# A change to a kernel

A Trainium2 kernel in Tile. Each change is traced through the code before it is run; then its result is given, and at the end why.

## The inputs

From the reference program:

~~~python
kernel_name = 'mk_conv_seq_d2_conv_nchw512_64207e'
def setup_inputs(seed: int = 0):
    np.random.seed(seed)
    _w = jnp.asarray
    def _rec_inputs():
        import jax
        import jax.numpy as jnp
        _gk = jax.random.key(seed)
        x = -0.0002928 + 1 * jax.random.normal(jax.random.fold_in(_gk, 1), (8, 512, 32, 32), jnp.float32)
        return x
    x = _rec_inputs()
    def _L0_conv_setup():
        import jax, jax.numpy as jnp
        import numpy as np
        GROUPS = 8
        N_HEADS = 8
        EPS = 1e-05
        key = jax.random.key(seed)
        ks = jax.random.split(key, 3)
        B, C, H, W = (8, 512, 32, 32)
        x = jax.random.normal(ks[0], (B, C, H, W), dtype=jnp.float32)
        qkv_w = jax.random.normal(ks[1], (3 * C, C), dtype=jnp.float32) * (1.0 / np.sqrt(C))
        proj_w = jax.random.normal(ks[2], (C, C), dtype=jnp.float32) * (1.0 / np.sqrt(C))
        return {'x': x, 'norm_gamma': jnp.ones((C,), jnp.float32), 'norm_beta': jnp.zeros((C,), jnp.float32), 'qkv_w': qkv_w, 'qkv_b': jnp.zeros((3 * C,), jnp.float32), 'proj_w': proj_w, 'proj_b': jnp.zeros((C,), jnp.float32)}
    _L0_conv_all = _L0_conv_setup()
    _L0_conv_in = {k: v for k, v in _L0_conv_all.items() if k in ('norm_gamma', 'norm_beta', 'qkv_w', 'qkv_b', 'proj_w', 'proj_b', )}
    del _L0_conv_all
    def _L1_conv_setup():
        import jax, jax.numpy as jnp
        import numpy as np
        EPS = 1e-05
        GROUPS = 8
        NUM_HEADS = 8
        def _group_norm(x, w, b):
            B, C, H, W = x.shape
            xg = x.reshape(B, GROUPS, -1)
            mean = xg.mean(axis=-1, keepdims=True)
            var = xg.var(axis=-1, keepdims=True)
            xn = ((xg - mean) * jax.lax.rsqrt(var + EPS)).reshape(B, C, H, W)
            return xn * w[None, :, None, None] + b[None, :, None, None]
        key = jax.random.key(seed)
        ks = jax.random.split(key, 6)
        C = 512
        s = 1.0 / np.sqrt(C)
        return {'x': jax.random.normal(ks[0], (8, C, 32, 32), dtype=jnp.float32), 'gn_w': jnp.ones((C,), jnp.float32), 'gn_b': jnp.zeros((C,), jnp.float32), 'wq': jax.random.normal(ks[1], (C, C), jnp.float32) * s, 'bq': jnp.zeros((C,), jnp.float32), 'wk': jax.random.normal(ks[2], (C, C), jnp.float32) * s, 'bk': jnp.zeros((C,), jnp.float32), 'wv': jax.random.normal(ks[3], (C, C), jnp.float32) * s, 'bv': jnp.zeros((C,), jnp.float32), 'wp': jax.random.normal(ks[4], (C, C), jnp.float32) * s, 'bp': jnp.zeros((C,), jnp.float32)}
    _L1_conv_all = _L1_conv_setup()
    _L1_conv_in = {k: v for k, v in _L1_conv_all.items() if k in ('gn_w', 'gn_b', 'wq', 'bq', 'wk', 'bk', 'wv', 'bv', 'wp', 'bp', )}
    del _L1_conv_all
    return {
        "x": x,
        "L0_conv_norm_gamma": _L0_conv_in["norm_gamma"],
        "L0_conv_norm_beta": _L0_conv_in["norm_beta"],
        "L0_conv_qkv_w": _L0_conv_in["qkv_w"],
        "L0_conv_qkv_b": _L0_conv_in["qkv_b"],
        "L0_conv_proj_w": _L0_conv_in["proj_w"],
        "L0_conv_proj_b": _L0_conv_in["proj_b"],
        "L1_conv_gn_w": _L1_conv_in["gn_w"],
        "L1_conv_gn_b": _L1_conv_in["gn_b"],
        "L1_conv_wq": _L1_conv_in["wq"],
        "L1_conv_bq": _L1_conv_in["bq"],
        "L1_conv_wk": _L1_conv_in["wk"],
        "L1_conv_bk": _L1_conv_in["bk"],
        "L1_conv_wv": _L1_conv_in["wv"],
        "L1_conv_bv": _L1_conv_in["bv"],
        "L1_conv_wp": _L1_conv_in["wp"],
        "L1_conv_bp": _L1_conv_in["bp"],
    }
~~~

## The kernel

This version passes the check below. Parts that the changes do not touch are left out, as marked.

~~~python
from collections import deque
from contextlib import ExitStack
import concourse.bass as bass
import concourse.tile as tile
from concourse import mybir
from concourse._compat import with_exitstack
from concourse.masks import make_identity
F32 = mybir.dt.float32
BF16 = mybir.dt.bfloat16
I32 = mybir.dt.int32
AF = mybir.ActivationFunctionType
ALU = mybir.AluOpType
# ... lines 13 to 16 left out
P = 128
B, C, H, W = 8, 512, 32, 32
S = H * W
NH = 8
HD = C // NH
# ... lines 22 to 24 left out
NC = C // P
NT = S // P
HALF = S // 2
# ... lines 28 to 31 left out
LEAD = 2
RP = 32
NQ = P // RP
CH = C // 2
A11, S3, A12, A22, S1, S2, S4 = range(7)
NW = 7
K, V, Q, O = range(4)
FACTOR = {1: A11, 2: A12, 3: S4, 4: A22, 5: S1, 6: S2, 7: S3}
ORDER = (1, 5, 6, 2, 7, 3, 4)
OUTER = (1, 2, 6, 5, 7, 3, 4)
LAST_ORDER = (1, 5, 6, 7, 2, 3, 4)
# ... lines 43 to 48 stand in the diff
        return self.vec_sb[:, at : at + 1]
def make_constants(nc, const, env, vecs):
    env.vec_sb = const.tile([P, 2 * NVEC], F32, name="vec_sb")
    env.load_vecs = lambda: nc.sync.dma_start(env.vec_sb, vecs)
    gsize = C // GROUPS
    env.blk = const.tile([P, P], F32, name="blk")
    nc.gpsimd.memset(env.blk, 0.0)
    for g in range(P // gsize):
        sl = slice(g * gsize, (g + 1) * gsize)
# ... lines 58 to 64 left out
):
    nc = tc.nc
    xpool = ctx.enter_context(tc.tile_pool(name="xpool", bufs=2))
    acts = ctx.enter_context(tc.tile_pool(name="acts", bufs=1))
    epool = ctx.enter_context(tc.tile_pool(name="epool", bufs=LEAD + 4))
    apool = ctx.enter_context(tc.tile_pool(name="apool", bufs=2))
    small = ctx.enter_context(tc.tile_pool(name="small", bufs=2))
    dram = ctx.enter_context(tc.tile_pool(name="dram", bufs=2, space=DRAM))
    ring = ctx.enter_context(tc.tile_pool(name="ring", bufs=RING))
    wdram = ctx.enter_context(tc.tile_pool(name="wdram", bufs=1, space=DRAM))
    ps, turns = {}, [0]
# ... lines 76 to 82 left out
    jobs = [(b0 + i, layer) for b0 in range(0, B, 2) for layer in range(2) for i in range(2)]
    xs = {}
    todo = []
    clock = [0.0]
    def later(delay, fn):
        todo.append((clock[0] + delay, fn))
    def advance(us):
        clock[0] += us
        due = sorted((t for t in todo if t[0] <= clock[0]), key=lambda t: t[0])
        for t in due:
            todo.remove(t)
            t[1]()
    def banks(half, use):
        if half in ps:
            ps.pop(half)[0].__exit__(None, None, None)
        turns[0] += 1
        guard = tc.tile_pool(
            name=f"ps{half}_{turns[0]}", bufs=2 if use == "two" else 1, space=PSUM,
            side=("left", "right")[half], reuse_waits="tile",
        )
        ps[half] = (guard, guard.__enter__())
# ... lines 104 to 106 left out
        return ps[half][1].tile([P, HALF], F32, tag=tag, name=name)
    def raw_block(layer, which, i, j):
        if which == O:
            w, at = wp[layer], 0
        else:
            w, at = wqkv[layer], {Q: 0, K: C, V: 2 * C}[which]
# ... lines 113 to 119 left out
    def factor(w, part):
# ... lines 121 to 124 left out
        elif part == 2:
# ... lines 126 to 128 left out
    def store_factors(w, layer, which):
        keep = wdram.tile([P, NW, 2, CH], F32, name=f"keep_{which}_{layer}")
        if (which, layer) == (O, 1):
            nc.sync.dma_start(keep, w)
        else:
            for s in (slice(S1, NW), slice(S3, S3 + 1)):
                nc.sync.dma_start(keep[:, s], w[:, s])
        factors[which, layer] = keep
    plan, held, raw = deque(), {}, set()
    def fetch():
        if not plan or len(held) == RING:
            return
        key = plan.popleft()
        n, which, o = key
        layer = jobs[n][1]
        w = ring.tile([P, NW, P], F32, tag="w", name=f"w_{which}_{n}_{o}")
        held[key] = w
        if (which, layer, o) in deep:
            nc.sync.dma_start(w, deep[which, layer, o])
        else:
            if o in BLOCK:
                src = raw_block(layer, which, *BLOCK[o])
# ... lines 151 to 157 stand in the diff
            return
        raw.discard(key)
        n, which, o = key
        w = held[key]
        for part in range(4):
            factor(w, part)
        keep = wdram.tile([P, NW, P], F32, name=f"deep_{which}_{jobs[n][1]}_{o}")
        deep[which, jobs[n][1], o] = keep
        later(1.0, lambda: nc.sync.dma_start(keep, w))
    def used(key):
        del held[key]
        later(2.5, fetch)
    def wide(w):
        return w.rearrange("p a b -> p (a b)")[:, : 2 * CH].rearrange("p (cc o) -> p cc o", cc=2)
    def x_tile(b):
        xs[b] = xpool.tile([P, NC, S], F32, tag="x", name=f"x_{b}")
        return xs[b]
    def load_x(b):
        for cc in range(NC):
            nc.sync.dma_start(xs[b][:, cc, :], x[b, cc * P : (cc + 1) * P, :])
    class Norm:
        def __init__(self, n):
            b, layer = jobs[n]
            self.n, self.b, self.layer = n, b, layer
            self.stats = small.tile([P, NC, 2, 6], F32, tag="stats", name=f"stats_{n}", bufs=1)
# ... lines 183 to 194 left out
        def sums(self, cc):
# ... lines 196 to 247 left out
        def apply(self, cc, cols=slice(0, S), scalar=True):
            to_, x, one = xn[0][:, cc, cols], xs[self.b][:, cc, cols], slice(cc, cc + 1)
# ... lines 250 to 257 left out
        def by_products(self, c, half, tag):
            dev = small.tile([P, 1], F32, tag="dev", name=f"dev_{c}", bufs=2)
            one = slice(c, c + 1)
            mean, mul, off = self.mr[:, one, 0], self.mul[:, one], self.off[:, one]
            box = []
            def averages():
                box.append(bank(half, tag, f"pm_{c}")[:, :1])
                nc.tensor.matmul(box[0], env.blk, self.mv[:, one, 0], start=True, stop=True)
            def deviation():
                pm = box.pop()
                nc.vector.tensor_sub(dev, self.mv[:, one, 0], pm)
                nc.vector.scalar_tensor_tensor(
                    dev, dev, dev, self.mv[:, one, 1], ALU.mult, ALU.add
                )
                nc.vector.tensor_scalar(mean, pm, -1.0, None, ALU.mult)
            def variance():
                box.append(bank(half, tag, f"pvar_{c}")[:, :1])
                nc.tensor.matmul(box[0], env.blk, dev, start=True, stop=True)
            def power():
                nc.vector.tensor_scalar(dev, box.pop(), EPS, None, ALU.add)
                nc.gpsimd.tensor_tensor(dev, dev, env.neg_half[:, one], ALU.pow)
            def scales():
                nc.vector.tensor_mul(mul, dev, env.vec(self.layer, GAMMA, c))
                nc.vector.scalar_tensor_tensor(
                    off, mean, mul, env.vec(self.layer, BETA, c), ALU.mult, ALU.add
                )
            return averages, deviation, variance, power, scales
    def norm_steps(n):
        norm = Norm(n)
        def place():
# ... lines 288 to 296 stand in the diff
            reads.append(lambda: (norm.by_count(), norm.gather()))
            return reads, [norm.groups, factors] + [lambda cc=cc: norm.apply(cc) for cc in range(NC)]
        reads = [lambda cc=cc, sh=sh: norm.stat(cc, sh) for cc in range(NC) for sh in range(2)]
        reads.append(norm.gather)
        steps = [norm.groups, factors] + [lambda cc=cc: norm.apply(cc) for cc in range(NC)]
        return reads, steps
    xn, tx, to = [None], [None], [None]
    qt, kt, vt = [None], [None], [None]
    def combine(src, t, part):
        b11, b12 = src[:, 0:2, :HALF], src[:, 0:2, HALF:]
        b21, b22 = src[:, 2:4, :HALF], src[:, 2:4, HALF:]
        if part == 0:
            nc.vector.tensor_sub(t[:, 0], b12, b11)
        elif part == 1:
            nc.vector.tensor_sub(t[:, 1], b22, t[:, 0])
        elif part == 2:
# ... lines 313 to 315 left out
    def right(src, t, o):
# ... lines 317 to 319 left out
        cols = slice(0, HALF) if o in (1, 2) else slice(HALF, S)
        return src[:, rows : rows + 2, cols]
    def inner_sums(part, direct):
        if direct:
# ... lines 324 to 327 left out
            def at(c):
                return d[:, c].rearrange("p (j t) e -> p j t e", j=2)
        else:
# ... lines 331 to 334 left out
            def at(c):
# ... lines 336 to 362 left out
    def half_phase(n, which, group, order):
        steps = []
        begins.clear()
        for i in range(2):
            by = {b: bank(i, b, f"{b}_{which}_{n}_{i}") for b in ("zyuv", "uvzy")[i]}
            product, put5, put, begin = group(i)
            steps.append(chain(product, put5, put, *(by[b] for b in "zyuv")))
            at = {1: by["z"], 5: by["v"], 2: by["y"]}
            begins.append(lambda o, begin=begin, at=at: begin(o, at[o]))
        thunks = []
        for o in order:
            key = (n, which, o)
# ... lines 375 to 385 left out
    def v_phase(n, order, first=None):
        vt[0] = acts.tile([P, NT, C], F32, tag="v", name=f"v_{n}")
        dst, src = vt[0], xn[0]
        def group(i):
            s5 = epool.tile([P, 2, HALF], F32, tag="e", name=f"s5_{n}_{i}")[:, 0, :]
            begun = []
            def one(o, ps, ti, cc, start):
                w = first[:, FACTOR[o]] if first is not None else wide(held[n, V, o])
                t0 = (2 * i + ti) * P
                nc.tensor.matmul(
# ... lines 396 to 398 left out
                    skip_group_check=True,
# ... lines 400 to 408 left out
            def tokens(ps):
                return ps.rearrange("p (t c) -> p t c", t=2)
            def put(oh, sh, ps):
                t0 = sh * NT // 2 + 2 * i
                to_ = dst[:, t0 : t0 + 2, oh * CH : (oh + 1) * CH]
                if sh == 0:
                    nc.scalar.copy(to_, tokens(ps))
                else:
                    nc.vector.tensor_add(to_, tokens(ps), tokens(s5))
# ... lines 418 to 429 left out
    class OutputSums:
        def __init__(self, n):
            self.n, self.src, self.at = n, qt[0], {}
        def steps(self, c):
            def first():
                n = self.n
                if c == 2:
                    t = to[0][:, 3].rearrange("p a (b e) -> p (a b) e", b=2)
                    slots = [t[:, i, :] for i in range(4)]
                elif c == 3:
                    slots = []
                    for i in range(2):
                        t = apool.tile([P, HALF], F32, tag="px", name=f"os_{n}_{c}_{i}")
                        slots += [t[:, :QT], t[:, QT:]]
                else:
                    if c == 4:
                        t = apool.tile([P, 2, HALF], F32, tag="rb", name=f"os_{n}_{c}", bufs=1)
                    else:
                        t = apool.tile([P, 2, HALF], F32, tag="acc", name=f"os_{n}_{c}")
                    t = t.rearrange("p a (b e) -> p (a b) e", b=2)
                    slots = [t[:, i, :] for i in range(4)]
                self.at[c] = slots
                self.pair = sums_of_four(right(self.src, to[0], OUTER[c]), slots)
                self.pair[0]()
# ... lines 454 to 486 stand in the diff
                    d = deep_t[0][:, :, {5: 0, 6: 1, 4: 2}[o], :]
                else:
                    d = deep_x[0][:, :, {1: 0, 7: 1, 2: 2, 3: 3}[o], :]
                sums = [d[:, i, :] for i in range(4)]
            moving = {
                1: r[:, 0, :QT], 2: r[:, 1, :QT], 3: r[:, 1, QT:],
                5: sums[0], 6: sums[1], 7: sums[2], 4: sums[3],
            }
            lhs = held[m, which, o]
            def bias(oo):
                if o in (1, 6, 7):
                    return None
                oc = oo if o == 2 else 2 + oo
                if which == O:
                    return (
                        out_step[:, layer, oo : oo + 1] if o == 3
                        else out_bias[:, layer, oc : oc + 1]
                    )
                if o == 3:
# ... lines 506 to 516 stand in the diff
                    if b is None:
                        nc.scalar.copy(to_, ps)
                    else:
                        nc.scalar.activation(to_, ps, AF.Identity, bias=b)
                elif ends and oo == 1:
                    nc.scalar.activation(to_, ps, AF.Identity, bias=b)
                    nc.vector.tensor_add(to_, to_, s5)
                elif b is None:
                    nc.vector.tensor_add(to_, ps, s5)
                else:
                    nc.vector.scalar_tensor_tensor(to_, ps, b, s5, ALU.add, ALU.add)
            return chain(product, lambda ps: nc.scalar.copy(s5, ps), put, z, y, u, w)
        def end(c):
            which, o = chains[c]
            m = job(which)
            used((m, which, o))
            def p(k):
# ... lines 534 to 539 stand in the diff
                def more(oh, sh, part, moved=False):
                    cols = slice(sh * HALF, (sh + 1) * HALF)
                    to_ = xt[:, 2 * oh : 2 * oh + 2, cols]
                    def go():
                        if moved:
                            nc.gpsimd.dma_start(to_, p(part), accum_op=ALU.add)
                        else:
                            nc.vector.tensor_add(to_, to_, p(part))
                        parts[oh, sh] -= 1
                        waiting[oh, sh] -= 1
                        if layer == 1 and parts[oh, sh] == 0:
                            rows = slice(oh * CH, (oh + 1) * CH)
                            later(8.0 if moved else 2.0, lambda: nc.sync.dma_start(
                                out[b, rows, cols].rearrange("(c p) s -> p c s", p=P), to_
                            ))
                    waiting[oh, sh] += 1
                    if not moved:
                        outer.append(go)
                    elif waiting[oh, sh] == 1:
                        go()
                    else:
                        outer.append(go)
                        free.append(go)
                if o == 1:
                    more(0, 0, 1, m > 0)
                elif o == 2:
                    more(0, 0, 2, True)
                elif o == 6:
                    add(p(6), p(6), p(1))
                    more(0, 1, 6)
                elif o == 5:
                    more(0, 1, 5)
                    more(1, 1, 5, m in (0, 2))
                elif o == 7:
                    add(p(7), p(7), p(6))
                    more(1, 0, 7)
                    more(1, 1, 7)
                elif o == 3:
                    more(0, 1, 3, True)
# ... lines 579 to 610 stand in the diff
                        outer.popleft()()
                        while outer and outer[0] in free:
                            outer.popleft()()
                    elif extra and extra[0][0] <= c:
                        extra.popleft()[1]()
                if j == 6:
                    end(c)
# ... lines 618 to 624 stand in the diff
        at = sorted((7 * c + 2 * j, c, j) for c in range(len(chains)) for j in range(7))
        at = [(c, j) for _, c, j in at]
        c = len(chains) - 1
# ... lines 628 to 634 stand in the diff
        return w
    def last_right(sh, o):
        at = slice(sh * QT, (sh + 1) * QT)
        if o in (4, 5, 6):
            return tx[0][:, {5: 0, 6: 1, 4: 2}[o], :, at]
        rows = 0 if o in (1, 7) else 2
        cols = 2 * sh + (0 if o in (1, 2) else 1)
        return qt[0][:, rows : rows + 2, cols * QT : (cols + 1) * QT]
    def last_sums(sh):
        def start():
            if sh == 0:
                tx[0] = acts.tile([P, 3, 2, HALF], F32, tag="t", name="t_last")
# ... lines 647 to 654 left out
    def last_proj(n, w, sh):
        b, layer = jobs[n]
        xt = xs[b]
        by = {t: bank(sh, t, f"{t}_last_{sh}") for t in ("zyuv", "uvzy")[sh]}
        z, y, u, w5 = (by[t] for t in "zyuv")
        def product(o, ps, start):
            r = last_right(sh, o)
            for oc in range(2):
                for cc in range(2):
                    nc.tensor.matmul(
# ... lines 665 to 667 left out
                        skip_group_check=True,
                    )
        def quarter(oh, ph):
            p0 = sh * HALF + ph * QT
            return xt[:, 2 * oh : 2 * oh + 2, p0 : p0 + QT]
# ... lines 673 to 677 left out
        def put(oh, ph, ps):
            to_ = quarter(oh, ph)
            for a in range(2):
                oc = 2 * oh + a
                nc.vector.scalar_tensor_tensor(
                    to_[:, a], chunks(ps)[:, a], out_bias[:, layer, oc : oc + 1], to_[:, a],
                    ALU.add, ALU.add,
                )
                nc.sync.dma_start(
                    out[b, oc * P : (oc + 1) * P, sh * HALF + ph * QT : sh * HALF + (ph + 1) * QT],
                    to_[:, a],
                )
# ... lines 690 to 693 left out
    class Attention:
# ... lines 695 to 702 left out
        def scores(self, i, tag="sc"):
            n, q, k = self.n, self.q, self.k
            groups, steps, es = self.groups, self.steps, self.es
            g, kc = steps[i]
            hp, sh = groups[g]
            sc = two_banks(tag, f"sc_{n}_{i}")
            for h in range(2):
                for j in range(2):
                    r = slice(j * HD, (j + 1) * HD)
                    k0 = kc * P + h * HD
                    nc.tensor.matmul(
                        sc[h * HD : (h + 1) * HD, j, :], k[r, hp, k0 : k0 + HD],
                        q[r, hp, sh * HALF : (sh + 1) * HALF], start=True, stop=True,
                    )
            e = epool.tile([P, 2, HALF], F32, tag="e", name=f"e_{n}_{i}")
            nc.scalar.activation(e, sc, AF.Exp, scale=SCALE)
            es[i] = e
            if i > 2:
                self.add(i)
        def add(self, i):
            g, kc = self.steps[i]
            acc, e = self.acc, self.es[i]
            if kc == 1:
                acc[g] = apool.tile([P, 2, HALF], F32, tag="acc", name=f"acc_{self.n}_{g}")
                nc.vector.tensor_add(acc[g], self.es[i - 1], e)
            elif kc > 1:
                nc.vector.tensor_add(acc[g], acc[g], e)
        def values(self, i):
            n, v = self.n, self.v
            groups, steps, es, po = self.groups, self.steps, self.es, self.po
# ... lines 733 to 745 left out
        def finish(self, g):
            n, q, m = self.n, self.q, g % 2
            hp, sh = self.groups[g]
            to_ = q[:, hp, sh * HALF : (sh + 1) * HALF]
# ... lines 750 to 771 left out
            def gather():
                for i in range(1, NQ):
                    src, to_ = r[i * RP : (i + 1) * RP, 0], r[first, i]
# ... lines 775 to 778 left out
            def invert():
# ... lines 780 to 782 left out
                box.append(apool.tile([P, 2, HALF], F32, tag="rb", name=f"rb_{n}_{g}", bufs=1))
# ... lines 784 to 788 left out
                else:
                    rt = small.tile([RP, 2, RP], F32, tag="rt", name=f"rt_{n}_{g}", bufs=1)
                    rd = dram.tile([2, 2, HALF], F32, tag="rd", name=f"rd_{n}_{g}")
# ... lines 792 to 794 left out
                    for j in range(2):
                        nc.sync.dma_start(
                            box[0][j * HD : (j + 1) * HD],
                            rd[:, j, :].unsqueeze(0).to_broadcast([HD, 2, HALF]),
# ... lines 799 to 801 left out
            def spread():
                if ends:
                    nc.vector.transpose(
                        box[0].rearrange("p m (b e) -> p m b e", e=RP),
                        ri[:, :, 0, :].unsqueeze(3).to_broadcast([P, 2, RP // 2, RP]),
                    )
            def normalise():
                nc.vector.tensor_mul(place, place, box[0])
# ... lines 810 to 816 stand in the diff
            self.values(0)
            if 2 in chores:
                chores[2]()
# ... lines 820 to 825 stand in the diff
                    self.finish(g)
                    advance(0.85)
                if i in chores:
                    chores[i]()
                advance(1.71)
    def judge():
        nc.vector.tensor_max(lmax, lmax, rmax)
        nc.vector.tensor_max(lmax[:, 0, :], lmax[:, 0, :], lmax[:, 1, :])
        worst = small.tile([RP, 2, RP], F32, tag="rt", name="worst", bufs=1)[:, 0, :]
        nc.vector.tensor_copy(worst, lmax[:, 0, :])
        nc.vector.tensor_reduce(worst[:, 0:1], lmax[:, 0, :], AX.X, ALU.max)
        turned = small.tile([RP, 2, RP], F32, tag="lt", name="turned", bufs=1)[:, 0, :]
        nc.vector.transpose(turned, worst)
        top = small.tile([1, 1], F32, tag="top", name="top")
        nc.vector.tensor_reduce(top, turned[0:1, :], AX.X, ALU.max)
        nc.vector.tensor_scalar(env.sound, top, SUM_LIMIT, None, ALU.is_le)
    def sums(n):
        def start():
# ... lines 844 to 857 stand in the diff
    def deep_steps(n):
        made = []
        def sums_(part, direct):
            if not made:
                made.append(True)
                d = acts.tile([P, 4, 7, QT], F32, tag="deep", name=f"deep_{n}")
                deep_x[0], deep_t[0] = d[:, :, :4, :], d[:, :, 4:, :]
            inner_sums(part, direct)
        return [
            lambda part=part, direct=direct: sums_(part, direct)
# ... lines 868 to 875 stand in the diff
        def load():
            bvb.append(apool.tile([P, C], F32, tag="px", name=f"bvb_{layer}"))
            nc.sync.dma_start(bvb[0], bv[layer : layer + 1, :].to_broadcast([P, C]))
            for i in range(2):
                rows.append(apool.tile([P, 2, HALF], F32, tag="acc", name=f"rows_{layer}_{i}"))
                nc.sync.dma_start(
                    rows[i],
                    wrows[layer][i * CH : (i + 1) * CH].rearrange("(oc p) c -> p oc c", p=P),
# ... lines 884 to 899 left out
    def first_factors(put, which_layers):
        box = []
        def start():
            box.append(acts.tile([P, 2, NW, 2, CH], F32, tag="deep", name=f"raw_{len(factors)}"))
# ... lines 904 to 906 left out
        at = 9
        for i, (which, layer) in enumerate(which_layers):
# ... lines 909 to 931 left out
        for sh in range(2):
# ... lines 933 to 963 left out
        for _ in range(2):
# ... lines 965 to 1032 left out
    for part in (1, 2, 3):
# ... lines 1034 to 1038 left out
        for i, which in enumerate((BK, BQ)):
# ... lines 1040 to 1045 left out
        plan.extend((0, which, o) for which in (K, Q) for o in OUTER)
        for _ in range(RING):
# ... lines 1048 to 1052 left out
    for thunk in first[6:-1]:
# ... lines 1054 to 1056 left out
    extra = deque((0, lambda part=part: factor(q0, part)) for part in range(4))
# ... lines 1058 to 1060 left out
    extra.extend((9, fn) for fn in bias_steps)
    reads, steps = norm_steps(1)
    for n in range(-1, len(jobs)):
        last = n + 1 == len(jobs)
        outs = None
        if n >= 0:
            chores = {}
            def put(i, fn):
                while i in chores:
                    i += 1
                chores[i] = fn
            if last:
                w = last_weights(n)
                for i, fn in enumerate(last_sums(0)):
                    put(44 + 3 * i, fn)
            else:
                if n == 0:
                    first_factors(put, [(O, 0), (V, 1)])
                elif n == 1:
                    first_factors(put, [(K, 1), (Q, 1)])
                elif n == 2:
                    first_factors(put, [(O, 1)])
                for i, (_, fn) in enumerate(extra):
                    put(2 + i, fn)
                at = (10, 19, 22, 24, 26, 28, 36, 39, 42, 45)
                if n == 0:
# ... lines 1087 to 1099 stand in the diff
            if last:
                for i, fn in enumerate(last_sums(1)):
                    later(7.0 + 0.8 * i, fn)
                later(13.0, judge)
                for sh in range(2):
                    last_proj(n, w, sh)
                break
            outs = OutputSums(n)
            out_sums(n, outs)
            first = v_phase(n + 1, ORDER)
            for thunk in first[:-1]:
                thunk()
            rest = first[-1:]
            extra = deque()
            if jobs[n][1] == 1 and jobs[n][0] + 2 < B:
                extra.append((11, lambda b=jobs[n][0] + 2: (x_tile(b), load_x(b))))
            if n == 1:
                load, bias_steps = make_out_bias(1)
                extra.append((8, load))
# ... lines 1119 to 1126 stand in the diff
            later(22.0, lambda: load_x(1))
        for thunk in both[1:]:
            thunk()
        banks(0, "two")
        att = Attention(n + 1)
        att.scores(0)
        att.scores(1)
        banks(1, "two")
        att.scores(2, "po")
# ... lines 1136 to 1141 left out
):
# ... lines 1143 to 1145 left out
    const = ctx.enter_context(tc.tile_pool(name="gconst", bufs=1))
    xpool = ctx.enter_context(tc.tile_pool(name="gx", bufs=1))
    acts = ctx.enter_context(tc.tile_pool(name="gacts", bufs=1))
    ppool = ctx.enter_context(tc.tile_pool(name="gp", bufs=4))
    ptpool = ctx.enter_context(tc.tile_pool(name="gpt", bufs=2))
    small = ctx.enter_context(tc.tile_pool(name="gsmall", bufs=2))
    ps_sc = ctx.enter_context(tc.tile_pool(name="gps_sc", bufs=2, space=PSUM))
    ps_tp = ctx.enter_context(tc.tile_pool(name="gps_tp", bufs=2, space=PSUM))
    ps_acc = ctx.enter_context(tc.tile_pool(name="gps_acc", bufs=2, space=PSUM))
# ... lines 1155 to 1229 left out
    def attention(layer, q, k, v):
        for hp in range(HP):
            for qb in range(S // QB):
# ... lines 1233 to 1262 left out
                po = ps_acc.tile([P, 512], F32, tag="acc", name=f"gpo{tag}")
# ... lines 1264 to 1315 left out
def kernel(**inputs):
# ... lines 1317 to 1320 left out
    c0, c1 = "L0_conv_", "L1_conv_"
# ... lines 1322 to 1360 left out
~~~

## The check

Each version is built for the chip and then run in the instruction-level simulator with its race detector on. The run must end, and the outputs must be finite and agree with the reference within bounds. A version can fail by a data race, a semaphore race, a deadlock, NaN or inf, wrong values, a read of memory that it has not written, or a refusal by the build. The simulator fills memory that was never written with NaN and refuses most reads of bytes that still belong to an earlier tile. Tile gives a tile its slot at its first write; tiles of one tag take their slots in the order in which the code first writes them, while other ready work may be reordered; a deadlock over slots is found when the kernel is built.

## Change 1, to the kernel above

~~~diff
--- before.py
+++ after.py
@@ -43,6 +43,9 @@
 QT = HALF // 2
 RING = 7
 BLOCK = {1: (0, 0), 2: (0, 1), 4: (1, 1)}
+AHEAD, TAIL = 0.8, 10.0
+PLACE = {2: (0, 0), 6: (0, 1), 5: (1, 1), 7: (1, 0)}
+DEEP_V = 3
 class Env:
     def vec(self, layer, which, cc):
         at = layer * NVEC + which + cc
@@ -151,7 +154,7 @@
             else:
                 src = factors[which, layer][:, FACTOR[o]]
             nc.sync.dma_start(wide(w), src)
-            if which != V:
+            if which != V or n >= DEEP_V:
                 raw.add(key)
     def prepare(key):
         if key not in raw:
@@ -288,9 +291,9 @@
             xn[0] = acts.tile([P, NC, S], F32, tag="xn", name=f"xn_{n}")
         def factors():
             norm.factors(slice(0, NC))
-            if n > 1:
+            if 1 < n <= DEEP_V:
                 place()
-        if n == 1:
+        if n == 1 or n > DEEP_V:
             reads = [place] + [lambda cc=cc: norm.sums(cc) for cc in range(NC)]
             reads.append(norm.less_mean)
             reads += [lambda cc=cc: norm.squares(cc) for cc in range(NC)]
@@ -454,33 +457,97 @@
             return [first, lambda: self.pair[1]()]
     def deep_phases(n, extra, outs=None, early=()):
         dst = {}
-        chains = [(which, o) for which in ((O, K, Q) if outs else (K, Q)) for o in OUTER]
-        tiles = {}
+        with_v = n >= DEEP_V
+        kinds = ((V,) if with_v else ()) + ((O,) if outs else ()) + (K, Q)
+        chains = [(which, o) for which in kinds for o in OUTER]
+        base = len(OUTER) if with_v else 0
+        tiles, spare = {}, {}
+        values, planned = deque(), deque()
+        began, free_at = [], [0.0]
+        def spend(us):
+            free_at[0] = max(free_at[0], clock[0]) + us
+        def next_work(c):
+            now = clock[0] - began[0]
+            if planned and planned[0][1] <= now:
+                _, _, _, us, fn = planned.popleft()
+            elif values:
+                us, fn = values.popleft()
+            elif planned and planned[0][0] <= now:
+                _, _, _, us, fn = planned.popleft()
+            elif outer:
+                fn = outer.popleft()
+                us = 0.0 if fn in free else 1.14
+            elif extra and extra[0][0] <= c - base:
+                us, fn = 0.65, extra.popleft()[1]
+            else:
+                return False
+            fn()
+            spend(us)
+            return True
+        def pump(c):
+            while free_at[0] < clock[0] + AHEAD and next_work(c):
+                pass
+        def plan_sums():
+            start, combined = out_combines(n - 1, outs)
+            c0, c1, c2, c3, c4, c5, c6 = (outs.steps(c) for c in range(7))
+            later(0.1, c0[0])
+            later(1.0, c0[1])
+            for since, by, for_, us, fn in (
+                (0.0, 13.5, 2, 1.14, start), (0.0, 15.0, 1, 0.75, c1[0]), (0.0, 16.0, 1, 0.7, c1[1]),
+                (0.0, 17.5, 2, 1.14, combined[0]), (0.0, 19.0, 2, 0.75, c2[0]),
+                (0.0, 20.0, 2, 0.7, c2[1]), (0.0, 21.5, 3, 0.75, c3[0]), (0.0, 22.5, 3, 0.7, c3[1]),
+                (0.0, 25.5, 4, 1.14, combined[1]), (0.0, 27.5, 4, 0.75, c4[0]),
+                (0.0, 28.5, 4, 0.7, c4[1]), (27.0, 30.5, 5, 0.75, c5[0]), (27.0, 31.5, 5, 0.7, c5[1]),
+                (0.0, 33.0, 6, 1.14, combined[2]), (31.0, 34.5, 6, 0.75, c6[0]),
+                (31.0, 35.5, 6, 0.7, c6[1]),
+            ):
+                planned.append((since, by, for_, us, fn))
         def job(which):
             return n - 1 if which == O else n
+        fives = {}
+        def quarter(which, oh, sh):
+            if which == V:
+                return vt[0][:, 4 * sh : 4 * sh + 4, oh * CH : (oh + 1) * CH]
+            return dst[which][:, 2 * oh : 2 * oh + 2, sh * HALF : (sh + 1) * HALF]
         def begin(c):
             which, o = chains[c]
             m = job(which)
             b, layer = jobs[m]
-            if o == OUTER[0] and which != O:
+            if o == OUTER[0] and which in (K, Q):
                 name = "k" if which == K else "q"
                 dst[which] = acts.tile([P, NC, S], F32, tag=name, name=f"{name}_{n}")
                 (kt if which == K else qt)[0] = dst[which]
             if c + 2 < len(chains):
                 ahead, oo = chains[c + 2]
                 prepare((job(ahead), ahead, oo))
-            if which == O and c in (3, 4):
+            if which == O and not with_v and c in (3, 4):
                 soon.extend(outs.steps(c + 2))
-            e = epool.tile([P, 2, HALF], F32, tag="e", name=f"p_{n}_{c}")
+            if which == O:
+                while any(for_ <= c - base for _, _, for_, _, _ in planned):
+                    planned.popleft()[-1]()
+            if which == V and c == 1:
+                vt[0] = acts.tile([P, NT, C], F32, tag="v", name=f"v_{n}")
+            if which == O or o not in PLACE:
+                e = epool.tile([P, 2, HALF], F32, tag="e", name=f"p_{n}_{c}")
+                if which == V:
+                    e = e.rearrange("p a (b c) -> p (a b) c", b=2)
+            else:
+                e = quarter(which, *PLACE[o])
             tiles[which, o] = e
-            s5 = small.tile([P, QT], F32, tag="s5", name=f"s5_{n}_{c}", bufs=3)
+            if which == V:
+                if c % 4 == 0:
+                    spare[c // 4] = epool.tile([P, 2, HALF], F32, tag="e", name=f"s5_{n}_{c}")
+                s5 = spare[c // 4].rearrange("p a (b c) -> p (a b) c", b=2)[:, c % 4, :]
+                fives[o] = s5
+            else:
+                s5 = small.tile([P, QT], F32, tag="s5", name=f"s5_{n}_{c}", bufs=3)
             half = (c + len(chains)) % 2
             ends = c + 1 == len(chains)
             names = "yvzu" if ends else ("vyuz", "zyuv")[(c // 2) % 2]
             z, y, u, w = (bank(half, b, f"{b}d_{n}_{c}")[:, :QT] for b in names)
             if which == O:
                 r = right(outs.src, to[0], o)
-                sums = outs.at[c]
+                sums = outs.at[c - base]
             else:
                 r = right(xn[0], tx[0], o)
                 if o in (4, 5, 6):
@@ -506,11 +573,25 @@
                     return bias_step[:, layer, int(which == Q), oo : oo + 1]
                 return env.vec(layer, BK if which == K else BQ, oc)
             def product(i, ps, start):
+                if which == V:
+                    for ti in range(2):
+                        tokens = slice(ti * P, (ti + 1) * P)
+                        nc.tensor.matmul(
+                            ps[:, tokens], moving[i][:, tokens], lhs[:, FACTOR[i], :],
+                            start=(start and ti == 0), stop=True, skip_group_check=True,
+                        )
+                    return
                 nc.tensor.matmul(
                     ps, lhs[:, FACTOR[i], :], moving[i], start=start, stop=True,
                     skip_group_check=True,
                 )
             def put(oo, ph, ps):
+                if which == V:
+                    nc.scalar.copy(
+                        e[:, 2 * ph : 2 * ph + 2, oo * P : (oo + 1) * P],
+                        ps.rearrange("p (t c) -> p t c", t=2),
+                    )
+                    return
                 to_ = e[:, oo, ph * QT : (ph + 1) * QT]
                 b = bias(oo)
                 if ph == 0:
@@ -534,6 +615,27 @@
                 return tiles[which, k]
             def add(to_, a, b):
                 outer.append(lambda: nc.vector.tensor_add(to_, a, b))
+            if which == V:
+                def add_five():
+                    to_ = p(o)[:, 2:4, :].rearrange("p t (o c) -> p t o c", o=2)
+                    five = fives[o].rearrange("p (t c) -> p t c", t=2).unsqueeze(2)
+                    nc.vector.tensor_add(to_, to_, five.to_broadcast([P, 2, 2, P]))
+                def plus(to_, a):
+                    values.append((1.14, lambda: nc.vector.tensor_add(to_, to_, a)))
+                values.append((0.62, add_five))
+                if o == 2:
+                    plus(p(2), p(1))
+                elif o == 6:
+                    plus(p(6), p(1))
+                elif o == 7:
+                    plus(p(7), p(6))
+                    plus(p(6), p(5))
+                    plus(p(5), p(7))
+                elif o == 3:
+                    plus(p(6), p(3))
+                elif o == 4:
+                    plus(p(7), p(4))
+                return
             if which == O:
                 b, layer = jobs[m]
                 xt = xs[b]
@@ -579,32 +681,37 @@
                 elif o == 4:
                     more(1, 0, 4, True)
                 return
-            d = dst[which]
-            def quarter(oh, sh):
-                return d[:, 2 * oh : 2 * oh + 2, sh * HALF : (sh + 1) * HALF]
             if o == 2:
-                add(quarter(0, 0), p(1), p(2))
+                add(p(2), p(2), p(1))
             elif o == 6:
                 add(p(6), p(6), p(1))
-            elif o == 5:
-                add(quarter(0, 1), p(6), p(5))
             elif o == 7:
                 add(p(7), p(7), p(6))
-                add(quarter(1, 1), p(7), p(5))
+                add(p(6), p(6), p(5))
+                add(p(5), p(5), p(7))
             elif o == 3:
-                add(quarter(0, 1), quarter(0, 1), p(3))
+                add(p(6), p(6), p(3))
             elif o == 4:
-                add(quarter(1, 0), p(7), p(4))
+                add(p(7), p(7), p(4))
         live, parts = {}, {(0, 0): 2, (0, 1): 3, (1, 1): 2, (1, 0): 2}
         waiting, free = dict.fromkeys(parts, 0), []
         soon, outer = deque(early), deque()
         def thunk(c, j):
             def go():
+                if with_v and not began:
+                    began.append(clock[0])
+                    free_at[0] = clock[0] + TAIL
                 if j == 0:
                     live[c] = begin(c)
                 order = LAST_ORDER if c + 1 == len(chains) else ORDER
                 live[c](order[j])
-                if order[j] in (7, 3):
+                if with_v:
+                    if chains[c][0] == V:
+                        pump(c)
+                    elif order[j] in (7, 3):
+                        spend(0.38)
+                        pump(c)
+                elif order[j] in (7, 3):
                     if soon:
                         soon.popleft()()
                     elif outer:
@@ -618,7 +725,8 @@
                     if c + 1 == len(chains):
                         while outer:
                             outer.popleft()()
-                advance(0.43)
+                        assert not values and not planned
+                advance(0.446 if chains[c][0] == V else 0.432)
             return go
         for which, o in chains[:2]:
             prepare((job(which), which, o))
@@ -628,7 +736,7 @@
         at[-10:] = [
             (c, 0), (c - 1, 4), (c, 1), (c, 2), (c - 1, 5), (c - 1, 6), (c, 3), (c, 4), (c, 5), (c, 6)
         ]
-        return [thunk(c, j) for c, j in at]
+        return [thunk(c, j) for c, j in at], plan_sums
     def last_weights(n):
         w = acts.tile([P, NW, 2, CH], F32, tag="deep", name="w_last")
         nc.sync.dma_start(w, factors[O, jobs[n][1]])
@@ -810,7 +918,7 @@
             times = (0.0, 0.2, 2.0, 4.0) if ends else (0.0, 7.6, 7.7, 16.2)
             for at, step in zip(times, (gather, invert, spread, normalise)):
                 later(at, step)
-        def run(self, chores):
+        def run(self, chores, between=None):
             steps = self.steps
             self.add(1)
             self.add(2)
@@ -820,6 +928,8 @@
             for i in range(3, len(steps) + LEAD):
                 if i < len(steps):
                     self.scores(i)
+                if i - LEAD == len(steps) - 1 and between:
+                    between()
                 self.values(i - LEAD)
                 g, kc = steps[i - LEAD]
                 if kc == NT - 1:
@@ -844,14 +954,17 @@
             tx[0] = acts.tile([P, 3, 2, HALF], F32, tag="t", name=f"t_{n}")
             combine(xn[0], tx[0], 0)
         return [start] + [lambda part=part: combine(xn[0], tx[0], part) for part in (1, 2, 3)]
-    def out_sums(n, outs):
+    def out_combines(n, outs):
         def start():
             to[0] = acts.tile([P, 4, 2, HALF], F32, tag="k", name=f"to_{n}")
             combine(outs.src, to[0], 0)
         def part(i):
             return lambda: combine(outs.src, to[0], i)
+        return start, [part(i) for i in (1, 2, 3)]
+    def out_sums(n, outs):
+        start, parts = out_combines(n, outs)
         c0, c1, c2, c3, c4 = (outs.steps(c) for c in range(5))
-        steps = c0 + [start] + c3 + c1 + [part(1)] + c2 + [part(2)] + c4 + [part(3)]
+        steps = c0 + [start] + c3 + c1 + [parts[0]] + c2 + [parts[1]] + c4 + [parts[2]]
         times = (0.1, 1.0, 2.5, 4.5, 5.5, 6.5, 7.5, 8.6, 14.0, 15.8, 16.5, 17.5, 19.2, 21.0)
         for at, step in zip(times, steps):
             later(at, step)
@@ -868,8 +981,8 @@
             for direct in (True, False) for part in range(4)
         ]
     def extend_plan(n):
-        plan.extend((n, V, o) for o in ORDER)
-        plan.extend((n - 1, O, o) for o in ORDER)
+        plan.extend((n, V, o) for o in (OUTER if n >= DEEP_V else ORDER))
+        plan.extend((n - 1, O, o) for o in (OUTER if n >= DEEP_V else ORDER))
         plan.extend((n, which, o) for which in (K, Q) for o in OUTER)
     def make_out_bias(layer):
         rows, bvb = [], []
@@ -1087,13 +1200,59 @@
                     for i, fn in zip((3, 3, 4, 5, 6, 8, 10, 11, 12, 13, 15), reads):
                         put(i, fn)
                     at = (22, 30, 34, 35, 37, 38, 41, 44, 47, 50)
+                elif n >= DEEP_V:
+                    for i, fn in zip((3, 3, 4, 5, 6, 8, 9, 10, 11, 12, 14), reads):
+                        put(i, fn)
+                    at = (20, 27, 28, 30, 31, 33, 35, 37, 39, 41)
+                elif n + 1 == DEEP_V:
+                    at = (10, 19, 22, 24, 26, 28, 30, 32, 35, 38)
                 for i, fn in zip(at, steps + sums(n + 1)):
                     put(i, fn)
                 deep_first = deep_steps(n + 1)
-                for at, fn in zip((52, 54, 57, 59), deep_first[4:]):
-                    put(at, fn)
-                put(61, lambda: (extend_plan(n + 1), [fetch() for _ in range(RING)]))
+                if n + 1 >= DEEP_V:
+                    for at, fn in zip((43, 45, 47, 49, 51, 53, 56, 58), deep_first):
+                        put(at, fn)
+                else:
+                    for at, fn in zip((52, 54, 57, 59), deep_first[4:]):
+                        put(at, fn)
+                def begin_plan():
+                    extend_plan(n + 1)
+                    for _ in range(RING):
+                        fetch()
+                if n + 1 < DEEP_V:
+                    put(61, begin_plan)
+                elif n + 1 < DEEP_V + 2:
+                    put(23, begin_plan)
+                    for i, o in enumerate(OUTER):
+                        put(29 + 3 * i, lambda o=o: prepare((n + 1, V, o)))
+                else:
+                    put(46, begin_plan)
             assert max(chores, default=0) < NT * len(att.groups)
+            if n + 1 >= DEEP_V and not last:
+                outs = OutputSums(n)
+                ahead = deque()
+                if jobs[n][1] == 1 and jobs[n][0] + 2 < B:
+                    ahead.append((11, lambda b=jobs[n][0] + 2: (x_tile(b), load_x(b))))
+                both, plan_sums = deep_phases(n + 1, ahead, outs)
+                def between():
+                    banks(0, "one")
+                    both[0]()
+                    both[1]()
+                att.run(chores, between)
+                extra = ahead
+                plan_sums()
+                banks(1, "one")
+                if n + 2 < len(jobs):
+                    reads, steps = norm_steps(n + 2)
+                for thunk in both[2:]:
+                    thunk()
+                banks(0, "two")
+                att = Attention(n + 1)
+                att.scores(0)
+                att.scores(1)
+                banks(1, "two")
+                att.scores(2, "po")
+                continue
             att.run(chores)
             banks(0, "one")
             banks(1, "one")
@@ -1119,8 +1278,9 @@
                 extra.extend((11, fn) for fn in bias_steps)
             if n + 2 < len(jobs):
                 reads, steps = norm_steps(n + 2)
-                extra.extend((15, fn) for fn in reads)
-        both = deep_phases(n + 1, extra, outs, deep_first[:4] if outs else ())
+                if n + 2 <= DEEP_V:
+                    extra.extend((15, fn) for fn in reads)
+        both, _ = deep_phases(n + 1, extra, outs, deep_first[:4] if outs else ())
         both[0]()
         rest[0]()
         if n < 0:
~~~

### Trace

1. The diff by hunk.
- Constants: `AHEAD`, `TAIL`, `PLACE`, `DEEP_V = 3`.
- `fetch`: V blocks with n >= 3 enter `raw`.
- `norm_steps`: `place()` moves (tag "xn").
- `deep_phases`: optional V chains, a DVE work queue, products placed in `vt`/`kt`/`qt`, s5 in tag "e".
- `product`/`put`/`end`: V forms; K/Q sums in place.
- `run(chores, between)`: PSUM half 0 changes before the last `values`.
- `out_combines`, `extend_plan`, the chore slots, and a new main-loop path for n+1 >= 3.

2. Is the in-place sum the same algebra? Before: (0,0)=p1+p2; p6+=p1; (0,1)=p6+p5+p3; p7+=p6; (1,1)=p7+p5; (1,0)=p7+p4. Now p2 lives in (0,0), p6 in (0,1), p5 in (1,1), p7 in (1,0). At o=7: `add(p(7), p(7), p(6))` takes p6 before p5 enters it, then p6+=p5, then p5+=p7. Each quarter matches. `tiles[which, 5]` exists at o=7, since OUTER puts 5 ahead of 7.

3. V matmul shapes. `moving[i][:, tokens]` is [128,128] stationary and `lhs[:, FACTOR[i], :]` is [128,128] moving, so each output is tokens by channels. ti=0 fills columns 0:128 and ti=1 fills 128:256 of one bank. Does the second need start? The Trainium skill's PSUM page says a first_mm clears the bank's written bits and that a later matmul without it overwrites where they are clear. ti=0 clears and ti=1 overwrites; later products accumulate on both halves. `start=(start and ti == 0)` is exactly right.

4. V layout. `e` becomes [P,4,256]; `put` writes token chunks 2ph:2ph+2 and channels oo*128. `quarter(V, oh, sh)` is `vt[:, 4sh:4sh+4, oh*256:...]`, also [P,4,256], as in `v_phase`. `add_five` adds s5, viewed [P,2,1,128] and broadcast to [P,2,2,128], to chunks 2:4, which are ph=1 for both oo. The K/Q path likewise adds s5 for ph=1 at each oo. It is queued before the sums that use that product, and `values` is FIFO. Operands are SBUF fp32 on VectorE starting at partition 0.

5. Slots of tag "e" (6). Order for n=3: s5_0, V1, s5_4, V3, V4, O1, then O2, O6 and so on. O2 takes V1's slot, whose last reader is p6+=p1 in `values`; O6 takes s5_0's, whose last reader is the add_five of chain 3. Neither reader depends on any O tile, so late tracing makes no cycle. Chain 0's two tiles come while about two attention e tiles are live. That fits.

6. Tags "v", "k", "q". `both[0]` and `both[1]` have keys 0 and 2, both chain 0. `vt[0]` is replaced at c == 1, after `att.run`, so `values(63)` reads the old v (and `self.v` holds it). K chain 15 (o=2) is the first writer of the new "k"; its key is 105, while O chain 13 ends at 91+12=103 and was the last reader of `to`. The Q tile comes later still, after all reads of `outs.src`.

7. PSUM during `between`. len(chains)=28, so chain 0 uses half 0, which `banks(0, "one")` prepared; chain 1 uses half 1 after `banks(1, "one")`. Chain 27 uses half 1, and `banks(0, "two")` follows all thunks. All scores are issued before `between`. Does `finish(7)` want a PSUM tile from half 0 after the switch? Those lines (750 to 771) are left out, and so is `two_banks`. This stays open.

8. Is q normalised before the sums read it? `began` is at `both[0]`; finish(7) follows 0.89 later. The passing schedule read all of q by 8.6 after the run, in part(1), so its last normalisation must be the short one (4.0), at about 4.9. Group 5 was finished about 29 earlier, so its 16.2 has passed. The first planned item waits for free_at, `clock[0] + TAIL`, less 0.8: about 9.2. c0 reads rows 0:2 of the first column half at about 3.5, as before relative to the run. Closed by TAIL.

9. Are outer sums traced before their products? `outs.at[c - base]` for c=7 comes from `later(0.1, ...)`. For c=8..13, `while any(for_ <= c - base ...)` drains the FIFO through that index. combined[0] precedes c2, and combined[1] and combined[2] precede c6. t[:,0] has to survive part 1, as chain o=5 read it after that before too. c5 reuses c0's "acc" slot, whose readers are PE products independent of c5.

10. Weights. For n+1=3, `begin_plan` at 25 fetches 7 V blocks, ring size 7; `prepare` at 29 to 48 factors them all. Job 3 is layer 1 and job 4 is layer 0; both take this branch (n+1 < 5). Job 5 (layer 0) and job 6 (layer 1) find `deep` copies. Earlier V blocks (n <= 2) stay unfactored for `v_phase`. The O blocks of layer 1 are fetched only after V chains end, after `store_factors` was traced in the n=2 chores. A key at c+2 is always held, since fetching runs up to seven ahead. No block is used unfactored.

11. Norm. reads for n > 3: place, 4 sums, less_mean, 4 squares, and the last make 11; the zip has 11 slots. steps + sums: 6+4=10 against 10 slots. Job 3's reads still come through `extra` (n+2 <= 3). Job 4's come in chores of n=3 at slot 3 and up; a leftover x load takes slot 2. Deep sums at 43 to 58 follow `sums` ending at 41 (38 for n=2). The "deep" tile then replaces the raw weights of n=2; the last of their chores is not visible.

12. The assertion `not values and not planned`: V queues 15 items, about 13.5 us, and planned is forced by chain 13. Fourteen K/Q chains give two pumps each and `values` outranks `outer`. It drains. Chores stay below 64.

13. Weighing. No fault follows from the printed lines. The riskiest new access is V's direct write into `vt`, closed by `if which == V and c == 1`, coming after the attention's last values. The residual doubts are `finish` with the switched PSUM half and slot pressure at build. The forecast is a pass.

Verdict before the run: it passes the check (chance of passing: 75 in 100).

### Result

The version deadlocked.

~~~text
DeadlockException: Deadlock detected!
Tile x_2_5904 (needed by I-5905, InstDMACopy from kernel.py::180) is waiting for a slot of tag 'x' of pool 'xpool' (bufs=2); all of that tag's slots are held by x_0_109, x_1_112.
Tile p_3_12_5491 (needed by I-5518, InstActivation from kernel.py::601) is waiting for a slot of tag 'e' of pool 'epool' (bufs=6); all of that tag's slots are held by p_3_10_5433, p_3_11_5466, p_3_6_5293, p_3_7_5333, p_3_9_5399, s5_3_4_5215.
Tile w_0_3_3_5559 (needed by I-5560, InstDMACopy from kernel.py::150) is waiting for a slot of tag 'w' of pool 'ring' (bufs=7); all of that tag's slots are held by w_0_3_1_5419, w_0_3_2_5453, w_0_3_5_5511, w_0_3_6_5482, w_0_3_7_5535, w_3_2_3_5353, w_3_2_4_5385.
If the tiles on a line above must be live at the same time, raise bufs= for their tag or give some of them another tag.
  line 1513, in kernel: with tile.TileContext(nc) as tc:
~~~

## Trying a fix

On the `e` line, `p_3_12` waits while `s5_3_4` and `p_3_6` are among six holders. Both need chain 6's `add_five`; `p_3_6` also needs `plus(p(7), p(4))`. `end(6)` queues these after the last V pump. Then `next_work` puts overdue `planned` items first, and O pumps only twice a chain, about one item each; recounted, `add_five` is traced about when chain 13 begins, after `p_3_12`'s first write, likely on VectorE behind chain 12's `put` into that tile. `outer`, which frees `p_3_7`, is later still. The `x` and `w` lines likely follow from this. A repair must trace the V sums earlier: at each O `begin`. Because this also advances `planned`, `c5[0]` must stay after chain 7's last read of the shared `acc` slot.

~~~diff
--- before.py
+++ after.py
@@ -498,5 +498,5 @@
                 (0.0, 20.0, 2, 0.7, c2[1]), (0.0, 21.5, 3, 0.75, c3[0]), (0.0, 22.5, 3, 0.7, c3[1]),
                 (0.0, 25.5, 4, 1.14, combined[1]), (0.0, 27.5, 4, 0.75, c4[0]),
-                (0.0, 28.5, 4, 0.7, c4[1]), (27.0, 30.5, 5, 0.75, c5[0]), (27.0, 31.5, 5, 0.7, c5[1]),
+                (0.0, 28.5, 4, 0.7, c4[1]), (29.0, 30.5, 5, 0.75, c5[0]), (29.0, 31.5, 5, 0.7, c5[1]),
                 (0.0, 33.0, 6, 1.14, combined[2]), (31.0, 34.5, 6, 0.75, c6[0]),
                 (31.0, 35.5, 6, 0.7, c6[1]),
@@ -524,4 +524,6 @@
                 soon.extend(outs.steps(c + 2))
             if which == O:
+                while values:
+                    values.popleft()[1]()
                 while any(for_ <= c - base for _, _, for_, _, _ in planned):
                     planned.popleft()[-1]()
~~~

Chain 8 begins just after `end(6)`, so all V sums are traced there, in their old order, long before `p_3_12` is written. `planned` then empties sooner and `outer` starts near chain 10, at about one add per chain; the recount leaves about four of six `e` slots live through chains 12 to 14. The remaining risk is a later slot wait in other jobs, or a fault that the deadlock hid. A pass is more likely than not. Chance of passing: 69 in 100.

The patched version passed the check.

The run confirms that the patched version builds and agrees with the reference; it was not run on a chip. Tracing V sums earlier cures the fault. The VectorE link stays inferred, and where a chain makes its first `put` is in left-out lines. By the printed times the first `outer` add comes at chain 11's first pump, not near chain 10, and about five slots, not four, are live at chains 13 and 14. "A repair must trace the V sums earlier" is too strong: a larger `bufs` or another tag, which the message offers, was not tried. "all V sums are traced there": chain 7's `begin` and pumps trace earlier ones. The "must" for `c5[0]` is unproven; 29.0 was not tested alone. The drain gives up metering, without `spend`; `outer` still has no slot bound.

## Why change 1 failed

The rule that decides the case, from the message and the repair: enough of the reads that release slots must be able to run before the write that needs a slot. Here they were traced after that write and did not run before it; tracing them ahead of it made sure. `begin` takes the next "e" tile whatever `values` and `outer` hold, and `pump` is metered by modelled time.

Before the change O had no `values` queue or planned items ahead of it: after `soon`, each pump point went to `outer`, so releasing adds followed the chains closely.

On a chip. The build stops while the instructions are being ordered, so no program exists and nothing reaches a chip.

The trace in hindsight. Step 5 went wrong. It listed tag "e" only as far as O2 and O6 and argued "Neither reader depends on any O tile, so late tracing makes no cycle". It took for granted that a reader traced late can always run early, and did not count on to the fifth, sixth and seventh O products, where `begin` allocates with no look at either queue.

Step 12 checked only that the queues are empty at the end, not what they hold at each allocation. It also miscounted: `values` receives 7 `add_five` and 7 `plus` items, 14 and not 15, worth about 12.3 us and not 13.5. With 13.26 us of `planned` work, which goes first once due, and 0.38 per `spend`, a backlog at chain 12 was there to be found. Step 13's "slot pressure at build" named the right area but followed nothing.

To carry over. When a change puts the last readers of pooled tiles into a queue that issues them later, list every first write of that tag in order and check, at each one, that enough releasing reads have already been issued or can surely run without that write; an empty queue at the end proves nothing.
